# A change to a kernel

A Trainium2 kernel in raw Bass. Each change is traced through the code before it is run; then its result is given, and at the end why.

## The inputs

From the reference program:

~~~python
kernel_name = 'mk_conv_preact_d2_conv_nchw512_r4_75d9f8'
~~~

The reference program's inputs, by name, type and shape:

~~~text
x: float32 [32, 128, 28, 28]
L0_conv_weight: float32 [128, 128, 3, 3]
L0_conv_bias: float32 [128]
L0_conv_mask_weight: float32 [128]
L0_conv_filter: float32 [128, 1]
L1_conv_ln_w: float32 [128]
L1_conv_ln_b: float32 [128]
L1_conv_q_w: float32 [128, 128]
L1_conv_k_w: float32 [128, 128]
L1_conv_v_w: float32 [128, 128]
L1_conv_o_w: float32 [128, 128]
L1_conv_W1: float32 [8, 16, 16]
L1_conv_b1: float32 [8, 1, 16]
L1_conv_ttt_ln_w: float32 [8, 16]
L1_conv_ttt_ln_b: float32 [8, 16]
L1_conv_lr_w: float32 [8, 1, 128]
L1_conv_lr_b: float32 [8, 1, 1]
L1_conv_tok_idx_delta: float32 [16]
L1_conv_post_w: float32 [128]
L1_conv_post_b: float32 [128]
~~~

## The kernel

This version passes the check below. Parts that the changes do not touch are left out, as marked.

~~~python
from contextlib import ExitStack
import numpy as np
import concourse.bass as bass
from concourse import mybir
ALU = mybir.AluOpType
ACT = mybir.ActivationFunctionType
AX = mybir.AxisListType
F32 = mybir.dt.float32
F16 = mybir.dt.float16
B, C, H, W = 32, 128, 28, 28
HW = H * W
PH, PW = H + 2, W + 2
GN_CH = 4
NH, HD, CS = 8, 16, 16
GB = 8
NG = B // GB
NCH = HW // CS
NSLOT = NCH * NG
ROWS = 14
HALF = ROWS * W
STATE_SCALE = 16.0
ROUND = 12582912.0
PROJ = 3 * C + NH
V_BIAS, V_MW, V_FILT, V_LNW, V_LNB, V_PW, V_PB = range(7)
NVEC = 7
R_G, R_B, R_LRB, R_DELTA = 0, C, 2 * C, 2 * C + NH
NROW = 2 * C + NH + CS
class Steps:
    def __init__(self, sem, names):
        self.sem, self.names = sem, names.split()
    def count(self, name, slot, back=0):
        k = len(self.names)
        if isinstance(slot, tuple):
            reg, mul, add = slot
            return reg * (mul * k) + ((add - back) * k + self.names.index(name) + 1)
        return (slot - back) * k + self.names.index(name) + 1
def reaches(slot, back):
    return isinstance(slot, tuple) or slot - back >= 0
def later(slot, d):
    return (slot[0], slot[1], slot[2] + d) if isinstance(slot, tuple) else slot + d
def phase(slot, m):
    return (slot[2] if isinstance(slot, tuple) else slot) % m
def exists(slot, n):
    return isinstance(slot, tuple) or 0 <= slot < n
def program(nc, x, convw, vecs, wqkvl, wo, rows, w1b1, gmat, ramp, ident, causal, blk, invtok, rope, out):
    ctx = ExitStack()
    with ctx:
        def sb(name, shape, dt=F32):
            return ctx.enter_context(nc.sbuf_tensor(name, shape, dt))
        def sem(name):
            return ctx.enter_context(nc.semaphore(name))
        def steps(name, names):
            return Steps(sem(name), names)
        xres = sb("xres", [C, B, HW])
        vec = sb("vec", [C, NVEC])
        row = sb("row", [128, NROW])
# ... lines 57 to 78 left out
        kb = sb("kb", [128, 4, 2, NH, 128], F16)
# ... lines 80 to 83 left out
        qt = sb("qt", [128, 2, 2, 2, 4, 128], F16)
# ... lines 85 to 90 left out
        wb = sb("wb", [128, NG, 2 * C])
        wb16 = sb("wb16", [128, NG, 2, 2 * C], F16)
# ... lines 93 to 105 left out
        qk = sb("qk", [128, 4, 2 * C])
        u = sb("u", [128, 4, C])
        ut = sb("ut", [128, 2, 2, C])
        lrt = sb("lrt", [128, 2, 4, NH])
        lr = sb("lr", [128, 4, NH])
        hl16 = sb("hl16", [128, 2, 2, 2, C], F16)
        kt = sb("kt", [128, 2, 2, 2, 4, 128], F16)
        qb = sb("qb", [128, 2, 2, NH, 128], F16)
        m32 = sb("m32", [128, 2, 4 * 128])
        m16 = sb("m16", [128, 2, 2, NH, 128], F16)
        zsq = sb("zsq", [128, C])
        zs = sb("zs", [128, 5, NH])
# ... lines 118 to 124 stand in the diff
        gr16 = sb("gr16", [128, 2, C], F16)
        osq = sb("osq", [128, C])
        osm = sb("osm", [128, 3, NH])
        ozh = sb("ozh", [128, C])
        ozg = sb("ozg", [128, C])
# ... lines 130 to 136 left out
        def bank(name, dt=F32):
            return ctx.enter_context(nc.psum_tensor(name, [128, 2048 // (4 if dt == F32 else 2)], dt))
        p_proj, p_norm, p_kt, p_qt, p_m = bank("p_proj"), bank("p_norm"), bank("p_kt", F16), bank("p_qt", F16), bank("p_m")
# ... lines 140 to 154 left out
        cv_s = steps("conv_scalar", "gx relu")
        cv_v = steps("conv_mask_vector", "rows cols weigh moment total floor inv ratio magic round dist absd row_part col_part masked")
        cv_p = steps("conv_mask_sum", "mask")
        cv_t = steps("conv_products", "half0 half1")
        ev_v = steps("conv_added", "half0 half1 bn0 bn1 image aggr")
        xs_p = steps("chunk_scaled", "scale shift")
        ln_t = steps("ln_transposes", "to_tokens to_channels")
# ... lines 162 to 180 stand in the diff
        FIRST_TABLES = 16 * 3
        ALL_TABLES = 16 * 12
        N_PREP = 16
        def img(b):
            return b[0] * b[1] + b[2] if isinstance(b, tuple) else b
# ... lines 186 to 200 left out
        def heads(ap):
            return ap.rearrange("p (h d) -> p h d", d=HD)
        def over_dims(ap):
            n = ap.shape[1]
            return ap.rearrange("p (h o) -> p h o", o=1).to_broadcast([128, n, HD])
        def chunk(slot):
            g = phase(slot, NG)
            if isinstance(slot, tuple):
                start = slot[0] * CS + (slot[2] // NG) * CS
            else:
                start = (slot // NG) * CS
# ... lines 212 to 218 stand in the diff
            with eng.Fori(2, NCH - 1) as n:
                for g in range(NG):
                    body((n, NG, g))
            for s in range(NG * (NCH - 1), NSLOT + LAST):
                body(s)
# ... lines 224 to 232 left out
        def _(sp):
            for dst, src in ((vec, vecs), (gmat_s, gmat), (ramp_s, ramp)):
                sp.dma_start(dst[:, :], src).then_inc(s_small, 16)
            sp.dma_start(xres[:, 0:GB, :], x[0:GB].rearrange("b c n -> c b n")).then_inc(s_x, 16)
            sp.dma_start(convw_s[:, :, :], convw.rearrange("c (t o) -> c t o", t=9)).then_inc(s_convw, 16)
            sp.wait_ge(s_small, FIRST_TABLES)
            for dst, src in ((row[:, :], rows), (wo_s[:, :], wo), (wqkvl_s[:, :], wqkvl), (ident_s[:, :], ident),
                             (blk_s[:, :], blk), (causal_s[:, :], causal), (invtok_s[:, :], invtok),
                             (rope_s[:, :, :, :], rope.rearrange("p (a n d) -> p a n d", a=2, d=HD)),
                             (w1b1_s[:, :, :], w1b1.rearrange("p (a c) -> p a c", a=2))):
                sp.dma_start(dst, src).then_inc(s_small, 16)
            for q in range(1, NG):
                sp.wait_ge(s_x, 16 * q)
                sp.dma_start(xres[:, q * GB:(q + 1) * GB, :],
# ... lines 247 to 253 stand in the diff
        @block.gpsimd
        def _(pool):
            pool.memset(pad[:, :, :, :], 0.0).then_inc(s_pad, 1)
            pool.memset(eps_s[:, 0:1], 1e-5).then_inc(s_pad, 1)
            pool.memset(eps_s[:, 1:2], 1e-6).then_inc(s_pad, 1)
            pool.memset(eps_s[:, 2:3], 1e-6 * STATE_SCALE * STATE_SCALE).then_inc(s_pad, 1)
            pool.memset(econst[:, :], float(np.e)).then_inc(s_pad, 1)
            def mask_sum(b):
# ... lines 262 to 264 left out
                pool.tensor_tensor(mk[:, :].rearrange("p (i j) -> p i j", j=W), a, c, ALU.add).then_inc(cv_p.sem, 1)
# ... lines 266 to 270 left out
            def xs_scale(s):
                if not exists(s, NSLOT):
                    return
                g, p = phase(s, NG), phase(s, 2)
                dst = xs[:, p, :].rearrange("p (b t) -> p b t", t=CS)
                if not isinstance(s, tuple) and s == 0:
                    pool.wait_ge(gn_v.sem, gn_v.count("shift", NG))
                if reaches(s, 2):
                    pool.wait_ge(ln_t.sem, ln_t.count("to_tokens", s, 2))
                apart(pool)
                pool.tensor_tensor(dst, chunk(s), gscale[:, g * GB:(g + 1) * GB].rearrange(
                    "p (b o) -> p b o", o=1).to_broadcast([C, GB, CS]), ALU.mult).then_inc(xs_p.sem, 1)
                pool.wait_ge(xs_p.sem, xs_p.count("scale", s))
                pool.tensor_tensor(dst, dst, gshift[:, g * GB:(g + 1) * GB].rearrange(
                    "p (b o) -> p b o", o=1).to_broadcast([C, GB, CS]), ALU.add).then_inc(xs_p.sem, 1)
            def rope_sum(s):
                if not exists(s, NSLOT):
                    return
                pool.wait_ge(rp_v.sem, rp_v.count("sin_hi", s))
                if reaches(s, 4):
                    pool.wait_ge(ou_p.sem, ou_p.count("qb", s, 4))
                if reaches(s, 4):
                    pool.wait_ge(rp_s.sem, rp_s.count("hi", s, 4))
                pool.tensor_tensor(qk[:, phase(s, 4), :], rope_a[:, phase(s, 2), :], rope_b[:, phase(s, 2), :],
                                   ALU.add).then_inc(rp_p.sem, 1)
            def rope_pow(s):
                if not exists(s, NSLOT):
                    return
                pool.wait_ge(rp_v.sem, rp_v.count("nlr", s))
                pool.tensor_tensor(lrt[:, phase(s, 2), 1, :], econst[:, :], lrt[:, phase(s, 2), 0, :],
                                   ALU.pow).then_inc(rp_p.sem, 1)
            def rope_lo(s):
# ... lines 303 to 305 left out
                pool.wait_ge(rp_p.sem, rp_p.count("qk", s))
                pool.tensor_tensor(hl16[:, phase(s, 2), :, 1, :],
                                   qk[:, phase(s, 4), :].rearrange("p (a c) -> p a c", a=2),
                                   hl16[:, phase(s, 2), :, 0, :], ALU.subtract).then_inc(rp_p.sem, 1)
            def target(s):
                if not exists(s, NSLOT):
# ... lines 312 to 322 stand in the diff
                pool.wait_ge(bd_s.sem, bd_s.count(f"mhi{h}", s))
                pool.wait_ge(bd_v.sem, bd_v.count(f"m{h}", s))
                pool.tensor_tensor(m16[:, phase(s, 2), 1, 4 * h:4 * h + 4, :],
                                   m32[:, h, :].rearrange("p (a c) -> p a c", a=4),
                                   m16[:, phase(s, 2), 0, 4 * h:4 * h + 4, :], ALU.subtract).then_inc(bd_p.sem, 1)
            def grad_xg(s):
                if not exists(s, NSLOT):
                    return
# ... lines 331 to 345 stand in the diff
                pool.wait_ge(rp_p.sem, rp_p.count("qk", s))
                if reaches(s, 1):
                    pool.wait_ge(ou_p.sem, ou_p.count("o", s, 1))
                pool.tensor_tensor(oqb[:, :], qk[:, phase(s, 4), 0:C], row[:, R_B:R_B + C], ALU.add).then_inc(ou_p.sem, 1)
            def out_o(s):
                if not exists(s, NSLOT):
                    return
                pool.wait_ge(ou_v.sem, ou_v.count("zh", s))
                pool.tensor_tensor(ozg[:, :], ozh[:, :], row[:, R_G:R_G + C], ALU.mult).then_inc(ou_p.sem, 1)
                pool.wait_ge(ou_p.sem, ou_p.count("zg", s))
                if reaches(s, 1):
# ... lines 357 to 374 stand in the diff
            act.wait_ge(s_pad, 5)
            def gn_root(i, first, n):
                act.wait_ge(gn_p.sem, gn_p.count("var", i))
                apart(act)
                act.activation(gstd[:, bass.ds(first, n)], p_gn[:, B:B + n], ACT.Sqrt,
                               bias=eps_s[:, 0:1]).then_inc(gn_s.sem, 1)
            def normalise(b):
# ... lines 382 to 385 left out
                act.activation(gx[:, phase(b, 2), :], image_of(b), ACT.Identity, bias=gshift[:, one(n)],
                               scale=gscale[:, one(n)]).then_inc(cv_s.sem, 1)
# ... lines 388 to 409 left out
            def ln_root(s):
                if not exists(s, NSLOT):
                    return
                p = phase(s, 2)
                act.wait_ge(ln_v.sem, ln_v.count("aggr", s))
                act.activation(lmv[:, p, 2:3], lmv[:, p, 1:2], ACT.Sqrt, bias=eps_s[:, 0:1]).then_inc(ln_s.sem, 1)
            def ln_affine(s):
# ... lines 417 to 419 left out
                if reaches(s, 2):
                    act.wait_ge(pj_t.sem, pj_t.count("proj", s, 2))
                act.activation(xnT[:, phase(s, 2), :], p_norm[:, 128:256], ACT.Identity,
                               bias=vec[:, V_LNB:V_LNB + 1], scale=vec[:, V_LNW:V_LNW + 1]).then_inc(ln_s.sem, 1)
            def rope_hi(s):
                if not exists(s, NSLOT):
# ... lines 426 to 432 stand in the diff
                if not exists(s, NSLOT):
                    return
                act.wait_ge(bd_t.sem, bd_t.count(f"kt{h}", s))
                if reaches(s, 2):
# ... lines 437 to 448 stand in the diff
                if not exists(s, NSLOT):
                    return
                act.wait_ge(sq_t.sem, sq_t.count("z", s))
                act.activation(zsq[:, :], p_z[phase(s, 2)][:, 0:C], ACT.Square).then_inc(sq_s.sem, 1)
            def z_root(s):
                if not exists(s, NSLOT):
                    return
                act.wait_ge(sq_v.sem, sq_v.count("sum", s))
                act.activation(zs[:, 1, :], zs[:, 0, :], ACT.Sqrt, bias=eps_s[:, 2:3], scale=1.0 / HD).then_inc(sq_s.sem, 1)
            def g_hi(s):
                if not exists(s, NSLOT):
# ... lines 460 to 476 stand in the diff
            def o_root(s):
                if not exists(s, NSLOT):
                    return
                act.wait_ge(ou_v.sem, ou_v.count("sum", s))
                act.activation(osm[:, 1, :], osm[:, 0, :], ACT.Sqrt, bias=eps_s[:, 2:3], scale=1.0 / HD).then_inc(ou_s.sem, 1)
            def o_root2(s):
                if not exists(s, NSLOT):
                    return
                act.wait_ge(ou_v.sem, ou_v.count("aggr", s))
                act.activation(omv[:, 2:3], omv[:, 1:2], ACT.Sqrt, bias=eps_s[:, 1:2]).then_inc(ou_s.sem, 1)
            def o_affine(s):
                if not exists(s, NSLOT):
# ... lines 489 to 511 stand in the diff
        def _(dve):
            def image_stats(b):
                for h in range(2):
                    if reaches(b, 1):
                        dve.wait_ge(bn1.sem, bn1.count("aggr", b, 1))
# ... lines 517 to 527 left out
                dve.wait_ge(gn_p.sem, gn_p.count("mean", i))
# ... lines 529 to 531 left out
                dve.wait_ge(gn_v.sem, gn_v.count("sq", i))
# ... lines 533 to 535 left out
                dve.wait_ge(gn_s.sem, gn_s.count("root", i))
                apart(dve)
                dve.reciprocal(gscale[:, cols], gstd[:, cols]).then_inc(gn_v.sem, 1)
                dve.wait_ge(gn_v.sem, gn_v.count("scale", i))
# ... lines 540 to 561 left out
                dve.wait_ge(cv_v.sem, cv_v.count("inv", b))
# ... lines 563 to 654 left out
            dve.wait_ge(ev_v.sem, ev_v.count("aggr", B - 1))
            gn_centre(NG, 0, B)
            gn_scale(NG, 0, B)
            def guard(f):
                return lambda s, *a: f(s, *a) if exists(s, NSLOT) else None
            @guard
            def ln_stats(s):
                p = phase(s, 2)
                dve.wait_ge(ln_t.sem, ln_t.count("to_tokens", s))
                apart(dve)
                dve.bn_stats(lst[:, p, :], p_norm[:, 0:C]).then_inc(ln_v.sem, 1)
                dve.wait_ge(ln_v.sem, ln_v.count("stats", s))
                apart(dve)
                dve.bn_aggr(lmv[:, p, 0:2], lst[:, p, :]).then_inc(ln_v.sem, 1)
            @guard
            def ln_norm(s):
                p = phase(s, 2)
                dve.wait_ge(ln_s.sem, ln_s.count("root", s))
                dve.reciprocal(lmv[:, p, 3:4], lmv[:, p, 2:3]).then_inc(ln_v.sem, 1)
                dve.wait_ge(ln_v.sem, ln_v.count("inv", s))
                if reaches(s, 2):
                    dve.wait_ge(ln_t.sem, ln_t.count("to_channels", s, 2))
                dve.tensor_scalar(xn0[:, p, :], p_norm[:, 0:C], lmv[:, p, 0:1], lmv[:, p, 3:4],
                                  ALU.subtract, ALU.mult).then_inc(ln_v.sem, 1)
            @guard
            def rotate(s):
                p = phase(s, 2)
                n = one(chunk_no(s))
                a16 = p_proj[:, 0:2 * C].rearrange("p (h d) -> p h d", d=HD)
                cos = rope_s[:, 0, n, :].to_broadcast([128, 2 * NH, HD])
                dve.wait_ge(pj_t.sem, pj_t.count("proj", s))
                if reaches(s, 2):
                    dve.wait_ge(rp_p.sem, rp_p.count("qk", s, 2))
                dve.tensor_tensor(heads(rope_a[:, p, :]), a16, cos, ALU.mult).then_inc(rp_v.sem, 1)
                for h in range(2):
                    lo, other = 8 * h, 8 - 8 * h
                    dve.tensor_tensor(heads(rope_b[:, p, :])[:, :, lo:lo + 8], a16[:, :, other:other + 8],
                                      rope_s[:, 1, n, lo:lo + 8].to_broadcast([128, 2 * NH, 8]),
                                      ALU.mult).then_inc(rp_v.sem, 1)
                if reaches(s, 2):
                    dve.wait_ge(rp_p.sem, rp_p.count("pow", s, 2))
                dve.tensor_tensor(lrt[:, p, 0, :], nlrb[:, :], p_proj[:, 3 * C:PROJ], ALU.subtract).then_inc(rp_v.sem, 1)
            @guard
# ... lines 698 to 704 stand in the diff
                return dve.tensor_tensor(dst.rearrange("p a h (b d) -> p (a h) b d", d=HD),
                                         part.rearrange("p a (h o d) -> p (a h) o d", o=1, d=HD)
                                         .to_broadcast([128, 2 * NH, GB, HD]),
                                         blk16[:, :].rearrange("p (o b d) -> p o b d", o=1, d=HD)
                                         .to_broadcast([128, 2 * NH, GB, HD]), ALU.mult)
            @guard
            def k_blocks(s):
# ... lines 712 to 741 stand in the diff
                if reaches(s, 1):
                    dve.wait_ge(bd_p.sem, bd_p.count(f"lo{h}", s, 1))
                dve.scalar_tensor_tensor(out=m32[:, h, :].rearrange("p (a c) -> p a c", a=4),
                                         in0=p_m[:, :].rearrange("p (a c) -> p a c", a=4), scalar=1.0,
                                         in1=cmask[:, :].rearrange("p (o c) -> p o c", o=1).to_broadcast([128, 4, 128]),
                                         op0=ALU.add, op1=ALU.mult).then_inc(bd_v.sem, 1)
            @guard
            def z_sum(s):
                dve.wait_ge(sq_s.sem, sq_s.count("sq", s))
                dve.tensor_reduce(zs[:, 0, :], heads(zsq[:, :]), AX.X, ALU.add).then_inc(sq_v.sem, 1)
            @guard
            def z_hat(s):
                dve.wait_ge(sq_s.sem, sq_s.count("root", s))
                dve.reciprocal(zs[:, 2, :], zs[:, 1, :]).then_inc(sq_v.sem, 1)
                dve.wait_ge(sq_v.sem, sq_v.count("inv", s))
                dve.tensor_tensor(heads(xh[:, :]), heads(p_z[phase(s, 2)][:, 0:C]), over_dims(zs[:, 2, :]),
                                  ALU.mult).then_inc(sq_v.sem, 1)
                dve.wait_ge(rp_v.sem, rp_v.count("lr", s))
                dve.tensor_tensor(zs[:, 3, :], zs[:, 2, :], lr[:, phase(s, 4), :], ALU.mult).then_inc(sq_v.sem, 1)
            @guard
            def z_prod(s):
                dve.wait_ge(sq_p.sem, sq_p.count("gxh", s))
                dve.tensor_tensor(gp[:, 1, :], gp[:, 0, :], xh[:, :], ALU.mult).then_inc(sq_v.sem, 1)
# ... lines 765 to 778 stand in the diff
            @guard
            def g_low(s):
                dve.wait_ge(sq_s.sem, sq_s.count("ghi", s))
                dve.wait_ge(sq_v.sem, sq_v.count("gr", s))
                dve.tensor_tensor(gr16[:, 1, :], gr[:, :], gr16[:, 0, :], ALU.subtract).then_inc(sq_v.sem, 1)
# ... lines 784 to 797 stand in the diff
                dve.tensor_reduce(osm[:, 0, :], heads(osq[:, :]), AX.X, ALU.add).then_inc(ou_v.sem, 1)
            @guard
            def o_hat(s):
                dve.wait_ge(ou_s.sem, ou_s.count("root", s))
                dve.reciprocal(osm[:, 2, :], osm[:, 1, :]).then_inc(ou_v.sem, 1)
                dve.wait_ge(ou_v.sem, ou_v.count("inv", s))
                dve.tensor_tensor(heads(ozh[:, :]), heads(p_z[phase(s, 2)][:, C:2 * C]), over_dims(osm[:, 2, :]),
                                  ALU.mult).then_inc(ou_v.sem, 1)
            @guard
            def o_stats(s):
                dve.wait_ge(ou_p.sem, ou_p.count("o", s))
                apart(dve)
                dve.bn_stats(ost[:, :], oo[:, :]).then_inc(ou_v.sem, 1)
                dve.wait_ge(ou_v.sem, ou_v.count("stats", s))
                apart(dve)
                dve.bn_aggr(omv[:, 0:2], ost[:, :]).then_inc(ou_v.sem, 1)
            @guard
            def o_norm(s):
                dve.wait_ge(ou_s.sem, ou_s.count("root2", s))
                dve.reciprocal(omv[:, 3:4], omv[:, 2:3]).then_inc(ou_v.sem, 1)
                dve.wait_ge(ou_v.sem, ou_v.count("inv2", s))
                if reaches(s, 1):
                    dve.wait_ge(ou_t.sem, ou_t.count("back", s, 1))
                dve.tensor_scalar(on[:, :], oo[:, :], omv[:, 0:1], omv[:, 3:4], ALU.subtract, ALU.mult).then_inc(ou_v.sem, 1)
            @guard
# ... lines 823 to 854 stand in the diff
            def gn_mean(i, first, n):
                pe.matmul(p_gn[:, 0:n], gmat_s[:, :], mv[:, bass.ds(first, n), 0:1].rearrange("c n o -> c (n o)"),
                          start=True, stop=True).then_inc(gn_p.sem, 1)
            def gn_var(i, first, n):
# ... lines 859 to 861 left out
            def conv(b, h):
# ... lines 863 to 866 left out
                for t in range(9):
                    r, c = h * ROWS + t // 3, t % 3
                    mm = pe.matmul(p_conv[p][h][:, 0:HALF].rearrange("o (i j) -> o i j", j=W), convw_s[:, t, :],
# ... lines 870 to 872 left out
            pe.wait_ge(bn1.sem, bn1.count("aggr", GB - 1))
# ... lines 874 to 880 left out
                    pe.wait_ge(bn1.sem, bn1.count("aggr", next_group_image(b, GB - 1)))
# ... lines 882 to 887 left out
            pe.wait_ge(ev_v.sem, ev_v.count("aggr", B - 1))
# ... lines 889 to 891 left out
            def guard(f):
                return lambda s, *a: f(s, *a) if exists(s, NSLOT) else None
            @guard
            def to_tokens(s):
                pe.wait_ge(xs_p.sem, xs_p.count("shift", s))
                if reaches(s, 1):
                    pe.wait_ge(ln_s.sem, ln_s.count("affine", s, 1))
                pe.transpose(p_norm[:, 0:C], xs[:, phase(s, 2), :], ident_s[:, :]).then_inc(ln_t.sem, 1)
            @guard
            def to_channels(s):
                pe.wait_ge(ln_v.sem, ln_v.count("norm", s))
                pe.transpose(p_norm[:, 128:256], xn0[:, phase(s, 2), :], ident_s[:, :]).then_inc(ln_t.sem, 1)
            @guard
            def project(s):
                pe.wait_ge(ln_s.sem, ln_s.count("affine", s))
                if reaches(s, 1):
                    pe.wait_ge(rp_v.sem, rp_v.count("kv", s, 1))
                pe.matmul(p_proj[:, 0:PROJ], xnT[:, phase(s, 2), :], wqkvl_s[:, :], start=True,
# ... lines 910 to 916 stand in the diff
                    for i in range(4):
                        c = (a * 4 + i) * 128
                        mm = pe.transpose(p_kt[:, c:c + 128], kb[:, phase(s, 4), a, 4 * h + i, :], ident16[:, :])
# ... lines 920 to 928 stand in the diff
                        mm = pe.transpose(p_qt[:, c:c + 128], qb[:, phase(s, 2), a, 4 * h + i, :], ident16[:, :])
                mm.then_inc(bd_t.sem, 1)
            HL = ((0, 0), (0, 1), (1, 0))
# ... lines 932 to 939 stand in the diff
                                       start=(j == 0), stop=(j == 2))
                mm.then_inc(bd_t.sem, 1)
            @guard
            def state_out(s):
# ... lines 944 to 950 stand in the diff
                    bias = wb16[:, g, a, C:2 * C].rearrange("p (o c) -> p o c", o=1).to_broadcast([128, 2, C])
                    pe.matmul(z[:, 0:2 * C].rearrange("p (o c) -> p o c", o=2), ident16[:, :], bias,
                              start=(a == 0), stop=False, skip_group_check=True)
                for base, op in ((0, kt), (C, qt)):
                    for h in range(NH):
                        cols = slice(base + h * HD, base + (h + 1) * HD)
                        for j, (a, c) in enumerate(HL):
                            mm = pe.matmul(z[:, cols], op[:, p, h // 4, a, h % 4, :], wb16[:, g, c, h * HD:(h + 1) * HD],
                                           start=False, stop=(j == 2), skip_group_check=True)
                mm.then_inc(sq_t.sem, 1)
            @guard
            def state_grad(s):
                p = phase(s, 2)
                z = p_z[p]
                pe.wait_ge(sq_v.sem, sq_v.count("glo", s))
                pe.wait_ge(bd_p.sem, bd_p.count("lo1", s))
                pe.wait_ge(bd_s.sem, bd_s.count("mhi1", s))
                for base, op, g in ((C, None, 0), (2 * C, kb, 0)):
                    for h in range(NH):
                        cols = slice(base + h * HD, base + (h + 1) * HD)
                        for j, (a, c) in enumerate(HL):
                            lhs = m16[:, p, a, h, :] if op is None else kb[:, phase(s, 4), a, h, :]
                            pe.matmul(z[:, cols], lhs, gr16[:, c, h * HD:(h + 1) * HD],
                                      start=False, stop=(j == 2), skip_group_check=True)
# ... lines 975 to 1003 stand in the diff
    f = np.float32
    p = np.arange(128)
    gmat = (p[:, None] // GN_CH == p[None, :] // GN_CH).astype(f) / f(GN_CH)
    ramp = np.tile(np.arange(1, H + 1, dtype=f), (128, 2))
# ... lines 1008 to 1011 left out
    inv = (f(1) / f(10000.0) ** (np.arange(0, HD, 2, dtype=f) / f(HD))).astype(f)
    pos = (np.arange(NCH)[None, :] * CS + (p % CS)[:, None]).astype(f)
    fr = pos[:, :, None] * inv[None, None, :]
    cos, sin = np.cos(fr).astype(f), np.sin(fr).astype(f)
# ... lines 1016 to 1046 left out
~~~

## The check

Each version is built for the chip and then run in the instruction-level simulator with its race detector on. The run must end, and the outputs must be finite and agree with the reference within bounds. A version can fail by a data race, a semaphore race, a deadlock, NaN or inf, wrong values, a read of memory that it has not written, or a refusal by the build. The simulator fills memory that was never written with NaN and refuses most reads of bytes that still belong to an earlier tile.

## Change 1, to the kernel above

~~~diff
--- before.py
+++ after.py
@@ -118,7 +118,7 @@
         xh = sb("xh", [128, C])
         xg = sb("xg", [128, C])
         gp = sb("gp", [128, 2, C])
-        m12 = sb("m12", [128, 4, NH])
+        m12 = sb("m12", [128, 2, NH])
         xm2 = sb("xm2", [128, C])
         ge = sb("ge", [128, 2, C])
         gr = sb("gr", [128, C])
@@ -162,19 +162,26 @@
         ln_v = steps("ln_vector", "stats aggr inv norm")
         ln_s = steps("ln_scalar", "root affine")
         pj_t = steps("projected", "proj")
-        rp_v = steps("rope_vector", "cos sin_lo sin_hi nlr kv kb qb lr_one lr_inv lr")
-        rp_p = steps("rope_pool", "qk lo pow ub u")
+        rp_v = steps("rope_vector", "cos sin_lo sin_hi nlr kv lr_one lr")
+        sp_v = steps("blocks_spread", "kb qb")
+        rp_p = steps("rope_pool", "qk lo pow")
+        tg_p = steps("target_pool", "ub u")
         rp_s = steps("rope_scalar", "hi")
         bd_t = steps("blocks_tensor", "kt0 qt0 m0 kt1 qt1 m1")
-        bd_s = steps("blocks_scalar", "kt0 mhi0 kt1 mhi1")
-        bd_v = steps("blocks_vector", "qt0 m0 qt1 m1")
+        bd_s = steps("blocks_scalar", "kt0 qt0 mhi0 kt1 qt1 mhi1")
+        bd_v = steps("blocks_vector", "m0 m1")
         bd_p = steps("blocks_low", "lo0 lo1")
-        sq_t = steps("state_tensor", "z grad")
-        sq_s = steps("state_scalar", "sq root ghi whi")
-        sq_v = steps("state_vector", "sum inv xh rl prod red mean xm2 e2 gr glo wb wlo")
-        sq_p = steps("state_pool", "xg gxh e")
-        ou_s = steps("out_scalar", "sq root root2 affine")
-        ou_v = steps("out_vector", "sum inv zh stats aggr inv2 norm added")
+        sq_t = steps("state_applied", "z")
+        sg_t = steps("state_gradients", "grad")
+        sq_s = steps("grad_scalar", "sq root ghi")
+        sq_v = steps("grad_vector", "sum inv xh rl prod red xm2 e e2 gr glo")
+        sq_p = steps("grad_pool", "xg gxh")
+        sw_s = steps("state_high", "whi")
+        sw_v = steps("state_vector", "wb wlo")
+        ou_s = steps("out_scalar", "sq root root2")
+        oa_s = steps("out_affine", "affine")
+        ou_v = steps("out_vector", "sum inv zh stats aggr inv2 norm")
+        ao_v = steps("out_added", "added")
         ou_p = steps("out_pool", "qb zg o")
         ou_t = steps("out_tensor", "back proj")
         block = ctx.enter_context(nc.Block())
@@ -212,7 +219,7 @@
             return xres[:, g * GB:(g + 1) * GB, bass.ds(start, CS)]
         def chunk_no(slot):
             return slot[0] + slot[2] // NG if isinstance(slot, tuple) else slot // NG
-        LEAD, LAST = 3, 1
+        LEAD, LAST = 4, 2
         def over_slots(eng, body):
             for s in range(-LEAD, 2 * NG):
                 body(s)
@@ -247,7 +254,7 @@
                              x[q * GB:(q + 1) * GB].rearrange("b c n -> c b n")).then_inc(s_x, 16)
             span = 7
             for c in range(NCH // span):
-                sp.wait_ge(ou_v.sem, ou_v.count("added", NG * span * (c + 1) - 1))
+                sp.wait_ge(ao_v.sem, ao_v.count("added", NG * span * (c + 1) - 1))
                 cols = slice(c * span * CS, (c + 1) * span * CS)
                 sp.dma_start(out[:, :, cols].rearrange("b c n -> c b n"), xres[:, :, cols]).then_inc(s_out, 16)
             sp.wait_ge(s_out, 16 * (NCH // span))
@@ -312,11 +319,11 @@
                     return
                 p = phase(s, 2)
                 pool.wait_ge(rp_v.sem, rp_v.count("kv", s))
-                pool.tensor_tensor(ut[:, p, 1, :], ut[:, p, 0, :], row[:, R_B:R_B + C], ALU.add).then_inc(rp_p.sem, 1)
-                pool.wait_ge(rp_p.sem, rp_p.count("ub", s))
+                pool.tensor_tensor(ut[:, p, 1, :], ut[:, p, 0, :], row[:, R_B:R_B + C], ALU.add).then_inc(tg_p.sem, 1)
+                pool.wait_ge(tg_p.sem, tg_p.count("ub", s))
                 if reaches(s, 4):
                     pool.wait_ge(sq_p.sem, sq_p.count("gxh", s, 4))
-                pool.tensor_tensor(u[:, phase(s, 4), :], ut[:, p, 1, :], row[:, R_G:R_G + C], ALU.mult).then_inc(rp_p.sem, 1)
+                pool.tensor_tensor(u[:, phase(s, 4), :], ut[:, p, 1, :], row[:, R_G:R_G + C], ALU.mult).then_inc(tg_p.sem, 1)
             def m_low(s, h):
                 if not exists(s, NSLOT):
                     return
@@ -331,15 +338,8 @@
                 pool.wait_ge(sq_v.sem, sq_v.count("xh", s))
                 pool.tensor_tensor(xg[:, :], xh[:, :], g2[:, :], ALU.mult).then_inc(sq_p.sem, 1)
                 pool.wait_ge(sq_p.sem, sq_p.count("xg", s))
-                pool.wait_ge(rp_p.sem, rp_p.count("u", s))
+                pool.wait_ge(tg_p.sem, tg_p.count("u", s))
                 pool.tensor_tensor(gp[:, 0, :], xg[:, :], u[:, phase(s, 4), :], ALU.add).then_inc(sq_p.sem, 1)
-            def grad_e(s):
-                if not exists(s, NSLOT):
-                    return
-                pool.wait_ge(sq_v.sem, sq_v.count("mean", s))
-                pool.wait_ge(sq_p.sem, sq_p.count("gxh", s))
-                pool.tensor_tensor(heads(ge[:, 0, :]), heads(gp[:, 0, :]), over_dims(m12[:, 2, :]),
-                                   ALU.subtract).then_inc(sq_p.sem, 1)
             def out_qb(s):
                 if not exists(s, NSLOT):
                     return
@@ -357,18 +357,17 @@
                     pool.wait_ge(ou_v.sem, ou_v.count("norm", s, 1))
                 pool.tensor_tensor(oo[:, :], ozg[:, :], oqb[:, :], ALU.add).then_inc(ou_p.sem, 1)
             def slot(s):
-                o, b3, b2, b1 = later(s, -1), later(s, 1), later(s, 2), later(s, 3)
+                a, o, b3, b2, b1, b0 = (later(s, d) for d in (-2, -1, 1, 2, 3, 4))
+                m_low(s, 1)
+                target(b3)
                 out_qb(o)
+                grad_xg(s)
+                out_o(o)
                 rope_sum(b2)
-                out_o(o)
-                grad_xg(s)
                 rope_lo(b2)
-                grad_e(s)
-                xs_scale(b1)
+                rope_pow(b2)
                 m_low(b3, 0)
-                rope_pow(b2)
-                m_low(b3, 1)
-                target(b2)
+                xs_scale(b0)
             over_slots(pool, slot)
         @block.scalar
         def _(act):
@@ -426,7 +425,7 @@
                     return
                 act.wait_ge(rp_p.sem, rp_p.count("qk", s))
                 if reaches(s, 2):
-                    act.wait_ge(rp_v.sem, rp_v.count("qb", s, 2))
+                    act.wait_ge(sp_v.sem, sp_v.count("qb", s, 2))
                 act.activation(hl16[:, phase(s, 2), :, 0, :],
                                qk[:, phase(s, 4), :].rearrange("p (a c) -> p a c", a=2), ACT.Copy).then_inc(rp_s.sem, 1)
             def kt_copy(s, h):
@@ -437,12 +436,20 @@
                     act.wait_ge(sq_t.sem, sq_t.count("z", s, 2))
                 act.activation(kt[:, phase(s, 2), h, :, :, :].rearrange("p a b c -> p (a b c)"), p_kt[:, :],
                                ACT.Copy).then_inc(bd_s.sem, 1)
+            def q_copy(s, h):
+                if not exists(s, NSLOT):
+                    return
+                act.wait_ge(bd_t.sem, bd_t.count(f"qt{h}", s))
+                if reaches(s, 2):
+                    act.wait_ge(sq_t.sem, sq_t.count("z", s, 2))
+                act.activation(qt[:, phase(s, 2), h, :, :, :].rearrange("p a b c -> p (a b c)"), p_qt[:, :],
+                               ACT.Copy).then_inc(bd_s.sem, 1)
             def m_hi(s, h):
                 if not exists(s, NSLOT):
                     return
                 act.wait_ge(bd_v.sem, bd_v.count(f"m{h}", s))
                 if reaches(s, 2):
-                    act.wait_ge(sq_t.sem, sq_t.count("grad", s, 2))
+                    act.wait_ge(sg_t.sem, sg_t.count("grad", s, 2))
                 act.activation(m16[:, phase(s, 2), 0, 4 * h:4 * h + 4, :],
                                m32[:, h, :].rearrange("p (a c) -> p a c", a=4), ACT.Copy).then_inc(bd_s.sem, 1)
             def z_sq(s):
@@ -460,17 +467,17 @@
                     return
                 act.wait_ge(sq_v.sem, sq_v.count("gr", s))
                 if reaches(s, 1):
-                    act.wait_ge(sq_t.sem, sq_t.count("grad", s, 1))
+                    act.wait_ge(sg_t.sem, sg_t.count("grad", s, 1))
                 act.activation(gr16[:, 0, :], gr[:, :], ACT.Copy).then_inc(sq_s.sem, 1)
             def w_hi(s):
                 if not exists(s, NSLOT):
                     return
-                act.wait_ge(sq_v.sem, sq_v.count("wb", s))
-                act.activation(wb16[:, phase(s, 4), 0, :], wb[:, phase(s, 4), :], ACT.Copy).then_inc(sq_s.sem, 1)
+                act.wait_ge(sw_v.sem, sw_v.count("wb", s))
+                act.activation(wb16[:, phase(s, 4), 0, :], wb[:, phase(s, 4), :], ACT.Copy).then_inc(sw_s.sem, 1)
             def o_sq(s):
                 if not exists(s, NSLOT):
                     return
-                act.wait_ge(sq_t.sem, sq_t.count("grad", s))
+                act.wait_ge(sg_t.sem, sg_t.count("grad", s))
                 if reaches(s, 1):
                     act.wait_ge(ou_v.sem, ou_v.count("sum", s, 1))
                 act.activation(osq[:, :], p_z[phase(s, 2)][:, C:2 * C], ACT.Square).then_inc(ou_s.sem, 1)
@@ -489,23 +496,25 @@
                     return
                 act.wait_ge(ou_t.sem, ou_t.count("back", s))
                 act.activation(onT[:, :], p_out[:, 0:128], ACT.Identity,
-                               bias=vec[:, V_PB:V_PB + 1], scale=vec[:, V_PW:V_PW + 1]).then_inc(ou_s.sem, 1)
+                               bias=vec[:, V_PB:V_PB + 1], scale=vec[:, V_PW:V_PW + 1]).then_inc(oa_s.sem, 1)
             def slot(s):
-                o, b3, b2, b1 = later(s, -1), later(s, 1), later(s, 2), later(s, 3)
+                a, o, b3, b2, b1, b0 = (later(s, d) for d in (-2, -1, 1, 2, 3, 4))
                 o_sq(o)
                 z_sq(s)
                 o_root(o)
                 z_root(s)
+                w_hi(o)
                 kt_copy(b3, 0)
+                q_copy(b3, 0)
                 rope_hi(b2)
                 m_hi(b3, 0)
                 kt_copy(b3, 1)
+                q_copy(b3, 1)
+                o_affine(a)
+                ln_root(b1)
                 g_hi(s)
                 o_root2(o)
-                ln_root(b1)
-                o_affine(o)
                 m_hi(b3, 1)
-                w_hi(s)
                 ln_affine(b1)
             over_slots(act, slot)
         @block.vector
@@ -698,7 +707,7 @@
             def k_minus_v(s):
                 dve.wait_ge(rp_p.sem, rp_p.count("qk", s))
                 if reaches(s, 2):
-                    dve.wait_ge(rp_p.sem, rp_p.count("ub", s, 2))
+                    dve.wait_ge(tg_p.sem, tg_p.count("ub", s, 2))
                 dve.tensor_tensor(ut[:, phase(s, 2), 0, :], qk[:, phase(s, 4), C:2 * C], p_proj[:, 2 * C:3 * C],
                                   ALU.subtract).then_inc(rp_v.sem, 1)
             def spread(dst, part):
@@ -712,30 +721,21 @@
                 dve.wait_ge(rp_p.sem, rp_p.count("lo", s))
                 dve.wait_ge(rp_s.sem, rp_s.count("hi", s))
                 if reaches(s, 4):
-                    dve.wait_ge(sq_t.sem, sq_t.count("grad", s, 4))
-                spread(kb[:, phase(s, 4), :, :, :], hl16[:, phase(s, 2), 1, :, :]).then_inc(rp_v.sem, 1)
+                    dve.wait_ge(sg_t.sem, sg_t.count("grad", s, 4))
+                spread(kb[:, phase(s, 4), :, :, :], hl16[:, phase(s, 2), 1, :, :]).then_inc(sp_v.sem, 1)
             @guard
             def q_blocks(s):
                 if reaches(s, 2):
                     dve.wait_ge(bd_t.sem, bd_t.count("qt1", s, 2))
-                spread(qb[:, phase(s, 2), :, :, :], hl16[:, phase(s, 2), 0, :, :]).then_inc(rp_v.sem, 1)
+                spread(qb[:, phase(s, 2), :, :, :], hl16[:, phase(s, 2), 0, :, :]).then_inc(sp_v.sem, 1)
             @guard
             def rate(s):
                 p = phase(s, 2)
                 dve.wait_ge(rp_p.sem, rp_p.count("pow", s))
-                dve.tensor_scalar(lrt[:, p, 2, :], lrt[:, p, 1, :], 1.0, None, ALU.add).then_inc(rp_v.sem, 1)
+                dve.tensor_scalar(lrt[:, p, 2, :], lrt[:, p, 1, :], 1.0, -HD / STATE_SCALE ** 2, ALU.add,
+                                  ALU.mult).then_inc(rp_v.sem, 1)
                 dve.wait_ge(rp_v.sem, rp_v.count("lr_one", s))
-                dve.reciprocal(lrt[:, p, 3, :], lrt[:, p, 2, :]).then_inc(rp_v.sem, 1)
-                dve.wait_ge(rp_v.sem, rp_v.count("lr_inv", s))
-                dve.tensor_scalar(lr[:, phase(s, 4), :], lrt[:, p, 3, :], -STATE_SCALE * STATE_SCALE / HD, None,
-                                  ALU.mult).then_inc(rp_v.sem, 1)
-            @guard
-            def q_copy(s, h):
-                dve.wait_ge(bd_t.sem, bd_t.count(f"qt{h}", s))
-                if reaches(s, 2):
-                    dve.wait_ge(sq_t.sem, sq_t.count("z", s, 2))
-                dve.tensor_copy(qt[:, phase(s, 2), h, :, :, :].rearrange("p a b c -> p (a b c)"),
-                                p_qt[:, :]).then_inc(bd_v.sem, 1)
+                dve.reciprocal(lr[:, phase(s, 4), :], lrt[:, p, 2, :]).then_inc(rp_v.sem, 1)
             @guard
             def m_mask(s, h):
                 dve.wait_ge(bd_t.sem, bd_t.count(f"m{h}", s))
@@ -765,14 +765,14 @@
                 dve.wait_ge(sq_v.sem, sq_v.count("prod", s))
                 dve.tensor_reduce(m12[:, 0:2, :].rearrange("p a h -> p (a h)"),
                                   heads(gp[:, :, :].rearrange("p a c -> p (a c)")), AX.X, ALU.add).then_inc(sq_v.sem, 1)
+            @guard
+            def z_grad(s):
                 dve.wait_ge(sq_v.sem, sq_v.count("red", s))
-                dve.tensor_scalar(m12[:, 2:4, :], m12[:, 0:2, :], 1.0 / HD, None, ALU.mult).then_inc(sq_v.sem, 1)
-            @guard
-            def z_grad(s):
-                dve.wait_ge(sq_v.sem, sq_v.count("mean", s))
-                dve.tensor_tensor(heads(xm2[:, :]), heads(xh[:, :]), over_dims(m12[:, 3, :]), ALU.mult).then_inc(sq_v.sem, 1)
-                dve.wait_ge(sq_p.sem, sq_p.count("e", s))
-                dve.wait_ge(sq_v.sem, sq_v.count("xm2", s))
+                dve.scalar_tensor_tensor(out=heads(xm2[:, :]), in0=heads(xh[:, :]), scalar=1.0 / HD,
+                                         in1=over_dims(m12[:, 1, :]), op0=ALU.mult, op1=ALU.mult).then_inc(sq_v.sem, 1)
+                dve.scalar_tensor_tensor(out=heads(ge[:, 0, :]), in0=over_dims(m12[:, 0, :]), scalar=-1.0 / HD,
+                                         in1=heads(gp[:, 0, :]), op0=ALU.mult, op1=ALU.add).then_inc(sq_v.sem, 1)
+                dve.wait_ge(sq_v.sem, sq_v.count("e", s))
                 dve.tensor_tensor(ge[:, 1, :], ge[:, 0, :], xm2[:, :], ALU.subtract).then_inc(sq_v.sem, 1)
                 dve.wait_ge(sq_v.sem, sq_v.count("e2", s))
                 dve.tensor_tensor(heads(gr[:, :]), heads(ge[:, 1, :]), over_dims(zs[:, 3, :]), ALU.mult).then_inc(sq_v.sem, 1)
@@ -784,14 +784,14 @@
             @guard
             def w_step(s):
                 g = phase(s, 4)
-                dve.wait_ge(sq_t.sem, sq_t.count("grad", s))
+                dve.wait_ge(sg_t.sem, sg_t.count("grad", s))
                 dve.scalar_tensor_tensor(out=wb[:, g, :], in0=p_z[phase(s, 2)][:, 2 * C:4 * C], scalar=tok[:, CS - 1:CS],
-                                         in1=wb[:, g, :], op0=ALU.mult, op1=ALU.add).then_inc(sq_v.sem, 1)
+                                         in1=wb[:, g, :], op0=ALU.mult, op1=ALU.add).then_inc(sw_v.sem, 1)
             @guard
             def w_low(s):
                 g = phase(s, 4)
-                dve.wait_ge(sq_s.sem, sq_s.count("whi", s))
-                dve.tensor_tensor(wb16[:, g, 1, :], wb[:, g, :], wb16[:, g, 0, :], ALU.subtract).then_inc(sq_v.sem, 1)
+                dve.wait_ge(sw_s.sem, sw_s.count("whi", s))
+                dve.tensor_tensor(wb16[:, g, 1, :], wb[:, g, :], wb16[:, g, 0, :], ALU.subtract).then_inc(sw_v.sem, 1)
             @guard
             def o_sum(s):
                 dve.wait_ge(ou_s.sem, ou_s.count("sq", s))
@@ -823,32 +823,30 @@
             def o_add(s):
                 dve.wait_ge(ou_t.sem, ou_t.count("proj", s))
                 dve.tensor_tensor(chunk(s), p_out[:, 128:256].rearrange("p (b t) -> p b t", t=CS), chunk(s),
-                                  ALU.add).then_inc(ou_v.sem, 1)
+                                  ALU.add).then_inc(ao_v.sem, 1)
             def slot(s):
-                o, b3, b2, b1 = later(s, -1), later(s, 1), later(s, 2), later(s, 3)
-                rotate(b2)
+                a, o, b3, b2, b1, b0 = (later(s, d) for d in (-2, -1, 1, 2, 3, 4))
+                k_blocks(b3)
+                q_blocks(b3)
+                w_step(o)
                 o_sum(o)
                 z_sum(s)
                 o_hat(o)
                 z_hat(s)
-                q_copy(b3, 0)
+                rotate(b2)
                 z_prod(s)
+                ln_stats(b1)
                 m_mask(b3, 0)
                 z_grad(s)
                 k_minus_v(b2)
                 o_stats(o)
                 g_low(s)
-                k_blocks(b2)
-                q_blocks(b2)
+                ln_norm(b1)
+                w_low(o)
+                m_mask(b3, 1)
+                rate(b2)
                 o_norm(o)
-                q_copy(b3, 1)
-                ln_stats(b1)
-                m_mask(b3, 1)
-                w_step(s)
-                ln_norm(b1)
-                rate(b2)
-                w_low(s)
-                o_add(o)
+                o_add(a)
             over_slots(dve, slot)
         @block.tensor
         def _(pe):
@@ -910,7 +908,7 @@
                           stop=True).then_inc(pj_t.sem, 1)
             @guard
             def k_transposed(s, h):
-                pe.wait_ge(rp_v.sem, rp_v.count("kb", s))
+                pe.wait_ge(sp_v.sem, sp_v.count("kb", s))
                 if reaches(s, 1 - h):
                     pe.wait_ge(bd_s.sem, bd_s.count("kt1" if h == 0 else "kt0", s, 1 - h))
                 for a in range(2):
@@ -920,9 +918,9 @@
                 mm.then_inc(bd_t.sem, 1)
             @guard
             def q_transposed(s, h):
-                pe.wait_ge(rp_v.sem, rp_v.count("qb", s))
+                pe.wait_ge(sp_v.sem, sp_v.count("qb", s))
                 if reaches(s, 1 - h):
-                    pe.wait_ge(bd_v.sem, bd_v.count("qt1" if h == 0 else "qt0", s, 1 - h))
+                    pe.wait_ge(bd_s.sem, bd_s.count("qt1" if h == 0 else "qt0", s, 1 - h))
                 for a in range(2):
                     for i in range(4):
                         c = (a * 4 + i) * 128
@@ -932,8 +930,9 @@
             @guard
             def k_dot_q(s, h):
                 p = phase(s, 2)
-                pe.wait_ge(bd_s.sem, bd_s.count(f"kt{h}", s))
-                pe.wait_ge(bd_v.sem, bd_v.count(f"qt{h}", s))
+                pe.wait_ge(bd_s.sem, bd_s.count(f"qt{h}", s))
+                if reaches(s, 1 - h):
+                    pe.wait_ge(bd_v.sem, bd_v.count("m1" if h == 0 else "m0", s, 1 - h))
                 for i in range(4):
                     for j, (a, c) in enumerate(HL):
                         mm = pe.matmul(p_m[:, i * 128:(i + 1) * 128], kt[:, p, h, a, i, :], qt[:, p, h, c, i, :],
@@ -944,7 +943,7 @@
                 p, g = phase(s, 2), phase(s, 4)
                 z = p_z[p]
                 if reaches(s, 4):
-                    pe.wait_ge(sq_v.sem, sq_v.count("wlo", s, 4))
+                    pe.wait_ge(sw_v.sem, sw_v.count("wlo", s, 4))
                 if reaches(s, 2):
                     pe.wait_ge(ou_v.sem, ou_v.count("zh", s, 2))
                 for a in range(2):
@@ -975,29 +974,31 @@
                 for c in range(2):
                     mm = pe.matmul(z[:, 3 * C:4 * C], blk16[:, :], gr16[:, c, :], start=False, stop=(c == 1),
                                    skip_group_check=True)
-                mm.then_inc(sq_t.sem, 1)
+                mm.then_inc(sg_t.sem, 1)
             @guard
             def out_back(s):
                 pe.wait_ge(ou_v.sem, ou_v.count("norm", s))
+                if reaches(s, 1):
+                    pe.wait_ge(ao_v.sem, ao_v.count("added", s, 1))
                 pe.transpose(p_out[:, 0:128], on[:, :], ident_s[:, :]).then_inc(ou_t.sem, 1)
             @guard
             def out_project(s):
-                pe.wait_ge(ou_s.sem, ou_s.count("affine", s))
+                pe.wait_ge(oa_s.sem, oa_s.count("affine", s))
                 pe.matmul(p_out[:, 128:256], wo_s[:, :], onT[:, :], start=True, stop=True).then_inc(ou_t.sem, 1)
             def slot(s):
-                o, b3, b2, b1 = later(s, -1), later(s, 1), later(s, 2), later(s, 3)
+                a, o, b3, b2, b1, b0 = (later(s, d) for d in (-2, -1, 1, 2, 3, 4))
+                state_grad(o)
+                state_out(s)
                 project(b2)
-                state_out(s)
+                to_tokens(b1)
                 k_transposed(b3, 0)
                 q_transposed(b3, 0)
+                out_back(a)
                 k_dot_q(b3, 0)
                 k_transposed(b3, 1)
                 q_transposed(b3, 1)
-                to_tokens(b1)
-                state_grad(s)
+                out_project(a)
                 k_dot_q(b3, 1)
-                out_back(o)
-                out_project(o)
                 to_channels(b1)
             over_slots(pe, slot)
 def _tables():
~~~

### Trace

1. Hunks in order.
- `m12` shrinks to [128, 2, NH].
- Step lists: `kb qb` go to `sp_v`, `ub u` to `tg_p`, `grad` to `sg_t`, `whi` to `sw_s`, `wb wlo` to `sw_v`, `affine` to `oa_s`, `added` to `ao_v`; `qt0 qt1` move from `bd_v` to `bd_s`; `lr_inv`, `mean` go; `e` moves to `sq_v`.
- `LEAD, LAST = 4, 2`; the store waits on `ao_v`.
- Pool: `target` uses `tg_p`, `grad_e` removed, new order.
- Scalar: new `q_copy` (`p_qt` to `qt`), renamed waits, new order.
- Vector: `rate` fused, `q_copy` removed, `z_grad` uses two `scalar_tensor_tensor`, new order.
- Tensor: renamed waits, new waits in `k_dot_q` (`bd_v`) and `out_back` (`ao_v`), new order.

2. Loop bounds. NCH = 49, NSLOT = 196. The `Fori` covers slots 8..191, the tail 192..197. Offsets -2..+4 in the loop reach slots 6..195, all real. The deepest back-wait, slot 7 with back 4, gives 3. `body(-4)` runs `xs_scale(0)`; `body(197)` runs `o_add(195)`, count 196 = 4·7·7 for the last store. The bounds hold.

3. Does the issue order on each semaphore match its names? Iteration s:
- `rp_v`: `rotate` (cos, sin_lo, sin_hi, nlr), `k_minus_v`, `rate` (lr_one, lr), all slot s+2. Seven names, seven increments.
- `rp_p`: `rope_sum`, `rope_lo`, `rope_pow`: qk lo pow.
- `bd_s`: kt0, qt0, mhi0, kt1, qt1, mhi1 in the scalar list.
- `bd_t`: kt0 qt0 m0 kt1 qt1 m1. `ln_t`: to_tokens, to_channels. `ou_t`: back, proj.
- `bd_p`: lo0(s+1) in iteration s, lo1(s+1) first in s+1.
- `sq_v`: sum, inv xh rl, prod red, xm2 e e2 gr, glo: eleven.
- `ou_v`: sum, inv zh, stats aggr, inv2 norm. `ou_s`: sq root root2. `ou_p`: qb zg o. `sw_v`: wb, wlo.
No count is met by a different instruction.

4. Is there a cycle? Iteration s run by hand, all of s-1 done:
- Vector `k_blocks(s+1)`, `q_blocks(s+1)` need lo/hi(s+1) from s-1. Pool `m_low(s,1)` needs mhi1(s), from s-1; `target(s+1)` needs kv(s+1), from s-1; `out_qb(s-1)` goes.
- Tensor `state_grad(s-1)` needs glo(s-1) and lo1(s-1), both issued in s-1. `state_out(s)` needs wlo(s-4), zh(s-2). `project`, `to_tokens`, `k_transposed(0)`, `q_transposed(0)`, `out_back(s-2)` (norm(s-2), added(s-3)) need only older work and kb/qb.
- Vector `w_step`; scalar `o_sq`, `z_sq`; vector `o_sum`, `z_sum`; scalar `o_root`, `z_root`, `w_hi`, `kt_copy`, `q_copy`; vector `o_hat`, `z_hat`, `rotate`.
- Pool `grad_xg`, `out_o`, `rope_sum`; scalar `rope_hi`; pool `rope_lo`, `rope_pow`. Vector `z_prod`, `ln_stats`, `m_mask(0)` after `k_dot_q(0)`.
- Scalar `m_hi(0)`, `kt_copy(1)`, `q_copy(1)`, `o_affine`, `ln_root`; vector `z_grad`, `k_minus_v`, `o_stats`; scalar `g_hi`; vector `g_low`, `ln_norm`, `w_low`.
- Tensor `out_project`, `k_dot_q(1)` (m0 done); pool `m_low(0)`; vector `m_mask(1)`, `rate`, `o_norm` (back(s-2) done), `o_add`. Tensor `to_channels`, scalar `m_hi(1)`, `ln_affine`.
Every wait is reachable.

5. PSUM banks. The Trainium skill, "PSUM — Partial Sum Buffer", says two engines on one bank and quadrant at once collide, reads against reads included, even on disjoint columns.
- `p_qt`, `p_kt`: tensor waits for the previous scalar copy through `bd_s`.
- `p_m`: `k_dot_q` waits m1(s-1) or m0(s); kt is covered since qt follows it on `bd_s`.
- `p_out`: back, affine, proj, add, and next back waits added(s-1).
- `p_proj`: `project` waits kv(s-1). `p_norm`: unchanged chain through affine(s-1).
- `p_z[p]`, slot t, `state_out(t)`: waits zh(t-2), which follows root(t-2), hence `o_sq(t-2)`; `w_step(t-2)` precedes `o_hat(t-2)` on the vector queue. `z_sq` → `z_hat` → `state_grad` is chained by root and glo.
- After `grad(t)`: scalar `o_sq(t)` reads `p_z[..][:, C:2 * C]` and vector `w_step(t)` reads `p_z[..][:, 2 * C:4 * C]`. C = 128 fp32, so columns 128..511, 2048 bytes in all: one bank, 128 partitions.

6. Are those two reads ordered? Previously `w_step(s)` ran in iteration s and `o_sq(s)` in s+1, and the scalar queue held `w_hi(s)`, waiting on wb(s), in front of it. Now both take `o` in the same iteration.
- `w_step(0)`, iteration 1: its one wait is `sg_t` ≥ 1. In front of it stand `k_blocks(2)`, `q_blocks(2)`, and iteration 0; their scalar waits reach at most into iteration 0 (hi(2), mhi-chain, root, ghi(0)).
- `o_sq(0)`, first on scalar in iteration 1: waits `sg_t` ≥ 1; for later slots also sum(t-1). The last vector work scalar has seen is m1(t+1) and norm of `ln_norm`, both in the prior iteration, before `w_step(t)`.
- `w_hi(o)` now comes after `o_sq(o)`, and `o_sum(o)` after `w_step(o)`. Each orders only later instructions.
Both are released by the same increment with no edge between them, for slot 0, a middle slot such as 100 (`sg_t` ≥ 101), and 195. This is an unordered scalar/vector pair on one bank. The declaration of `p_z` is left out; the column range fits one bank as `bank()` builds it.

7. `state_out(s)` reads `kt`, `qt` with no `bd_s` wait of its own. `k_dot_q(s,1)` in the previous iteration waited qt1(s) earlier on the tensor queue, which covers all four copies.

8. SBUF reuse.
- `gr16`: `g_hi` waits grad(s-1); `g_low` follows ghi.
- `m16`: `m_hi` waits grad(s-2); `m_low` follows mhi. `m32[:, 1]`: `m_mask(s+1,1)` waits lo1(s), which followed mhi1(s).
- `hl16` low half: `rope_lo(s+2)` against `q_blocks(s)`; its first lines are left out. Pool has already waited xh(s), later on vector than `q_blocks(s)`.
- `wb16` high half: `w_hi(t)` follows wb(t), after grad(t), after `state_out(t)`.
- `gp[:, 0]`: read by `e`(s-1); `grad_xg(s)` waits xh(s), later on the vector queue.
- `on`: `o_norm(t)` waits back(t-1). `onT`: `o_affine(t)` waits back(t), after proj(t-1) on the tensor queue.
- `xres`: `xs_scale(s+4)` and `o_add(s-2)` touch different group or chunk columns.
- In `z_grad`, e2 waits `e`, count 8 of the slot, which includes xm2 at 7.
These close on printed waits.

9. Arithmetic. Old lr = -(256/16)/(1+pow) = -16/(1+pow). New: 1/((1+pow)·(-16/256)) = -16/(1+pow). `xm2` = xh·m12[1]/16; `ge0` = gp0 - m12[0]/16. Equal to the old forms, and `m12[:, 0:2]` is written by `red` first.

10. Operand legality. `q_copy` reads fp16 PSUM on the scalar engine and writes SBUF, which is allowed. The new `scalar_tensor_tensor` inputs are SBUF from partition 0, with 3-D patterns. Seven more semaphores leave the total under the 256 on the core, of which some are reserved.

11. Weighing. No deadlock, miscount or value change turned up. The one fault is step 6: `o_sq(t)` and `w_step(t)` read the same `p_z` bank from two engines with nothing ordering them, present on every slot from slot 0 in iteration 1. Both are reads of disjoint columns, so the outcome depends on the check treating read against read as a bank conflict, as the skill describes it for the chip. The forecast is a PSUM bank conflict at the first such pair.

Verdict before the run: it fails with a data race (chance of passing: 35 in 100).

### Result

The version failed with a data race.

~~~text
PsumBankConflict: PSUM bank conflict (core 0): Activation READ(p_z0) and the earlier DVE READ(p_z0) both use PSUM bank 5, partitions 0-31, and nothing orders them: the earlier instruction is DVE instruction #902 and engine Activation is only synchronized with DVE instructions through #897.
Prior Instruction I-4332 : DVE TensorScalarPtr wait:S[state_gradients]>=1 out=[dt.float32@wb_set:[[1024, 128], [1, 256]]] in=[dt.float32@p_z0_set+256:[[512, 128], [1, 256]], dt.float32@tok_set+15:[[16, 128], [1, 1]], dt.float32@wb_set:[[1024, 128], [1, 256]]] op0=AluOpType.mult reverse0=False op1=AluOpType.add reverse1=False apply_transpose=False is_tensor_scalar_addr=False is_scalar_tensor_tensor=True is_tensor_tensor_scan=False negate_second_output=False  update:S[state_vector]++1
Current Instruction I-1320 : ACT Activation wait:S[state_gradients]>=1 out=[dt.float32@osq_set:[[128, 128], [1, 128]]] in=[dt.float32@p_z0_set+128:[[512, 128], [1, 128]], 0, 1, 0] func=ActivationFunctionType.Square  update:S[out_scalar]++1
~~~

## Trying a fix

Step 6 of the trace found this fault: DVE #902 is `w_step(0)` on `p_z0` columns 256..511, Activation is `o_sq(0)` from column 128, bank 5. Both wait only for `state_gradients` >= 1, and Activation knows DVE through #897. A repair must order this pair; `w_step` can take the `sq` wait that `o_sum` makes next.

~~~diff
--- before.py
+++ after.py
@@ -786,4 +786,5 @@
                 g = phase(s, 4)
                 dve.wait_ge(sg_t.sem, sg_t.count("grad", s))
+                dve.wait_ge(ou_s.sem, ou_s.count("sq", s))
                 dve.scalar_tensor_tensor(out=wb[:, g, :], in0=p_z[phase(s, 2)][:, 2 * C:4 * C], scalar=tok[:, CS - 1:CS],
                                          in1=wb[:, g, :], op0=ALU.mult, op1=ALU.add).then_inc(sw_v.sem, 1)
~~~

`w_step(t)` now starts after the Square of `o_sq(t)` has finished. The next scalar read of that bank is `z_sq(t+2)`, which follows `zh(t)` through `state_out(t+2)`. Besides the prior iteration's work on its queue, `o_sq(t)` needs only `grad(t)` and `sum(t-1)`, and none of these waits for `w_step(t)`, so no cycle arises, and no count changes. The remaining risk is a second fault in left-out lines, such as the opening of `rope_lo`; the other printed bank and buffer reuses are closed by waits. Chance of passing: 88 in 100.

The patched version passed the check.

The patched version passed, so the conflict on `p_z` is gone and no second fault showed; it was not run on a chip. The added wait cures the fault: `w_step(t)` starts only once the Square of `o_sq(t)` is complete. It gives up the overlap of these two reads, which the bank rule forbids. By the code, moving `w_step(o)` below `o_sum(o)`, which already makes this wait, would serve too; that was not run.

## Why change 1 failed

The rule is in the Trainium skill, "PSUM — Partial Sum Buffer": two engines on one bank and quadrant at once collide, reads against reads on disjoint columns included. Before the change, `w_hi(s)`, which waits on `wb`, stood ahead of `o_sq` of the same slot on the scalar queue. A chip would be harmed whenever the reads overlap in time: the skill gives status 1004 and mostly wrong data for colliding readers (not run).

The trace in hindsight. The forecast was right, and by the real cause. Step 6 decided it by naming `o_sq(0)`, `w_step(0)`, their shared `sg_t` wait and the lost `w_hi` ordering.

Step 2 is false in "slot 7 with back 4, gives 3": no printed function at offset -1 waits back 4. The deepest printed wait is `state_out(8)` on `wlo`, slot 4. Step 5 is false in "columns 128..511, 2048 bytes in all", if the bytes are those of the named columns: those 384 columns hold 1536 bytes, and the whole bank holds 2048.

Step 6 rested on the left-out `p_z` declaration; the message shows 512 columns in bank 5. The `hl16` item in step 8 mentions left-out lines, but it closes on the printed `xh` wait in `grad_xg`, which stands ahead of `rope_lo` on the pool queue. The result settles step 11's doubt: the check counts read against read. The trace named no second fault, and the patched version showed none.

To carry over. When a change reorders or re-offsets the stages of a software pipeline, list every pair of accesses by two engines to one PSUM bank and quadrant, within a slot and across slots that share the bank, reads on disjoint columns included. Find the wait that orders each pair in the new order, since an earlier wait on the same queue may have supplied that order before.
